# A change to a kernel

A Trainium2 kernel in Tile for eight cores. Each change is traced through the code before it is run; then its result is given, and at the end why.

## The inputs

From the reference program:

~~~python
kernel_name = 'mk_adj_resnorm_d4_adj_r2_fe804f'
~~~

The reference program's inputs, by name, type and shape, before any split over the cores:

~~~text
x: bfloat16 [4096, 128]
adj: bfloat16 [4096, 4096]
L0_gnn_W: bfloat16 [128, 128]
L0_gnn_b: bfloat16 [128]
L1_gnn_gat_W: bfloat16 [3, 128, 128]
L1_gnn_gat_a: bfloat16 [3, 256, 1]
L1_gnn_edge_Wih: bfloat16 [384, 128]
L1_gnn_edge_Whh: bfloat16 [384, 128]
L1_gnn_edge_bih: bfloat16 [384]
L1_gnn_edge_bhh: bfloat16 [384]
L1_gnn_node_Wih: bfloat16 [384, 128]
L1_gnn_node_Whh: bfloat16 [384, 128]
L1_gnn_node_bih: bfloat16 [384]
L1_gnn_node_bhh: bfloat16 [384]
L2_gnn_W: bfloat16 [128, 128]
L2_gnn_bias: bfloat16 [128]
L2_gnn_b: bfloat16 [1]
L3_gnn_evals: bfloat16 [4096]
L3_gnn_t: bfloat16 [1]
~~~

## The kernel

This version passes the check below. Parts that the changes do not touch are left out, as marked.

~~~python
import math
import concourse.bass as bass
import concourse.tile as tile
from concourse import mybir
from concourse.kernels.custom_comms import mesh
AF = mybir.ActivationFunctionType
ALU = mybir.AluOpType
AX = mybir.AxisListType
BF = mybir.dt.bfloat16
F32 = mybir.dt.float32
I32 = mybir.dt.int32
RG = [list(range(8))]
G = 32
DELTA = 136.0
SHIFT = 68.0
HEAD = 10.0
COVER = G * DELTA - HEAD - 2.0
EPS = 1e-5
def input_shard_spec():
    return {}
ENG = mybir.EngineType
class K:
# ... lines 23 to 29 stand in the diff
    va = k.small.tile([128, 2, n, 2], F32, tag="l_va", name="l_va")
    rs = k.small.tile([128, 2, n, 2], F32, tag="l_rs", name="l_rs")
    t = {}
    def stats(*qs):
        st = {}
        for q in qs:
            t[q] = make(q)
        for q in qs:
            st[q] = k.small.tile([128, 6], F32, tag="l_st", name="l_st")
            nc.vector.bn_stats(st[q][:], t[q])
        for q in qs:
            nc.vector.bn_aggr(mv[:, q, :], st[q][:])
    def power(i):
        v = mv[:, 2 * i:2 * i + 2, 1]
        nc.vector.tensor_scalar(va[:, i, 0, :], v, EPS, None, ALU.add)
        if extra:
            nc.vector.tensor_scalar(va[:, i, 1, :], v, extra, None, ALU.mult)
        nc.gpsimd.tensor_tensor(rs[:, i], va[:, i], k.mhalf[:, 0:2 * n].rearrange("p (a b) -> p a b", a=n), ALU.pow)
# ... lines 48 to 65 stand in the diff
    a = [k.psa.tile([128, 128], F32, tag="a", name=name) for _ in range(2)]
    b = k.psw.tile([128, 2, 512], F32, tag="w", name=name)
    return [a[0][:], a[1][:], b[:, 0, 0:128], b[:, 1, 0:128]]
def warm(k, rhs, n):
    t = k.psa.tile([128, 512], F32, tag="a", name="warm")
    for _ in range(n):
        k.nc.tensor.matmul(t[:], k.idn[:], rhs, start=True, stop=True)
def transpose_weights(k, dst, src, n, eng=None):
    nc = k.nc
    pt = k.psw.tile([128, n, 128], BF, tag="w", name="ptw")
    for i in range(n):
        nc.tensor.transpose(pt[:, i, :], src[:, i, :], k.idn[:])
# ... lines 78 to 81 left out
def plan_attention(chains):
    share = {"D": 0.31, "A": 0.41, "P": 0.28}
    acc = {"D": 0.3, "A": 0.1, "P": 0.0}
    how = []
    for u in range(48):
        for x in acc:
            acc[x] += share[x]
        if u >= 45:
            acc["P"] -= 1.0
        best = max(acc, key=acc.get)
        acc[best] -= 1.0
        how.append(best)
    lat, switch = 0.13, 0.11
    best = None
    for need in (1, 2, 3):
        for limit in (6, 8):
# ... lines 98 to 104 stand in the diff
                t = free["PE"]
                fs = sorted(slots)
                ready = [x for x in queue["num"] if x[0] <= t]
                nf = sum(s <= t for s in fs) if nxt < 48 and nxt - done < limit else 0
                if nf and (cfg == "sel" or nf >= need or not ready):
                    cand.append((t, 0, "PE", "sel", nxt))
                elif ready:
                    cand.append((t, 0, "PE", "num", min(ready)[1]))
                else:
                    if queue["num"]:
                        x = min(queue["num"])
                        cand.append((max(t, x[0]), 0, "PE", "num", x[1]))
# ... lines 117 to 125 left out
                t, _, e, kind, u = min(cand)
                if kind == "x":
                    _, d, fn = chains[u][pos[u]]
# ... lines 129 to 150 left out
                else:
# ... lines 152 to 154 left out
                    if kind != "copy":
                        queue["num"].append((t + d + lat, u, "num"))
                    else:
                        queue["DVE" if how[u] == "A" else "Pool"].append((t + d + lat, u, how[u]))
                    if kind in ("copy", "D"):
                        slots.append(t + d + lat)
            end = max(free.values())
            if best is None or end < best[0]:
                best = (end, need, limit, evs)
    evs = sorted(best[3], key=lambda x: x[0])
    ends = {}
    for _, kind, u in evs:
# ... lines 167 to 187 stand in the diff
        v = slice(256 * i, 256 * i + 256)
        n = T["n"]
        return v, T["r"][:, v], T["h"][:, v], T["z"][:, v], T["m"][:, v], n[:, v], T["pn"][:, 0, v]
    def m1(i):
        v, r, h, z, m, n, p = half(i)
        nc.vector.scalar_tensor_tensor(m, r, 1.0, h, ALU.add, ALU.mult)
    def m2(i):
        v, r, h, z, m, n, p = half(i)
        nc.vector.tensor_tensor(m, p, m, ALU.add)
# ... lines 197 to 199 left out
    def d1(i):
        v, r, h, z, m, n, p = half(i)
        if add is not None:
            nc.gpsimd.tensor_tensor(h, n, add[:, v], ALU.add)
        nc.vector.tensor_tensor(m, hT[:, v], n, ALU.subtract)
    def d2(i):
        v, r, h, z, m, n, p = half(i)
        nc.vector.scalar_tensor_tensor(m, z, 1.0, m, ALU.add, ALU.mult)
# ... lines 208 to 217 stand in the diff
        ("DVE", 0.34, lambda: m2(0)),
        ("DVE", 0.34, lambda: m2(1)),
        ("ACT", 0.4, lambda: n1(0)),
        ("ACT", 0.4, lambda: n1(1)),
    ]
    for f in (d1, d2, d3):
        steps += [("DVE", 0.34, lambda f=f: f(0)), ("DVE", 0.34, lambda f=f: f(1))]
    return steps
def make_h0(k, w0, xl, b0):
    nc = k.nc
    w0t = k.big.tile([128, 128], BF, name="w0t")
    transpose_weights(k, w0t[:], w0, 1)
    xlT = k.big.tile([128, 512], BF, name="xlT")
    transpose_weights(k, xlT[:], xl, 4, nc.scalar)
    h0 = k.big.tile([128, 4, 128], F32, tag="h0", name="h0")
    ph = k.psw.tile([128, 4, 128], F32, tag="w", name="ph")
    for q in range(4):
        nc.tensor.matmul(ph[:, q, :], xlT[:, q * 128:(q + 1) * 128], w0t[:], start=True, stop=True)
    nc.vector.tensor_tensor(h0[:], ph[:], b0[:].unsqueeze(1).to_broadcast([128, 4, 128]), ALU.add)
    return h0
# ... lines 238 to 249 left out
        k.tc, k.nc, k.big, k.work, k.small, k.psw, k.psa, k.ph = tc, nc, big, work, small, psw, psa, ph
        body(k, ins, outs[0])
def body(k, ins, out):
    tc, nc, big, work, small, psw, psa = k.tc, k.nc, k.big, k.work, k.small, k.psw, k.psa
    adj, x = ins["adj"], ins["x"]
    pid = nc.partition_id()
    idn = big.tile([128, 128], BF, name="idn")
    k.idn = idn
# ... lines 258 to 262 left out
    nidn = big.tile([128, 128], BF, name="nidn")
    nc.vector.tensor_scalar(nidn[:], idn[:], -1.0, 1.0, ALU.mult, ALU.add)
    k.nidn = nidn
# ... lines 266 to 276 left out
    step = big.tile([96, 3, 4, G], BF, name="step")
    stepb = big.tile([96, 3, 4, G], BF, name="stepb")
    step96 = big.tile([96, 96], BF, name="step96")
    hsel = big.tile([96, 3], F32, name="hsel")
    w0 = big.tile([128, 1, 128], BF, name="w0")
    nc.scalar.dma_start(out=w0[:, 0, :], in_=ins["L0_gnn_W"][:, :])
# ... lines 283 to 288 stand in the diff
    ars = []
    for j in range(8):
# ... lines 291 to 298 stand in the diff
        nc.sync.dma_start(out=t[:], in_=ins["L1_gnn_" + nm][:, :].rearrange("(g o) i -> o g i", g=3))
        wsrc[nm] = t
    gw = big.tile([128, 3, 128], BF, name="gw")
    nc.sync.dma_start(out=gw[:], in_=ins["L1_gnn_gat_W"][:, :, :].rearrange("h i o -> i h o"))
# ... lines 303 to 310 left out
    nc.sync.dma_start(out=b2[:], in_=ins["L2_gnn_bias"][:].unsqueeze(0).to_broadcast([128, 128]))
# ... lines 312 to 330 left out
    ra = big.tile([7, 4], F32, name="ra")
    rb = big.tile([7, 4], F32, name="rb")
    for t, b in ((ra, 0), (rb, 3)):
        nc.gpsimd.memset(t[:], 1.0)
        nc.gpsimd.affine_select(t[:], t[:], pattern=[[1, 4]], compare_op=ALU.is_equal, fill=0.0, base=b, channel_multiplier=-1)
    nc.vector.tensor_tensor(ra[:], ra[:], rb[:], ALU.add)
    lev = big.tile([128, 3, G], F32, name="lev")
    levi = big.tile([128, 3, G], I32, name="levi")
    nc.gpsimd.iota(levi[:], pattern=[[0, 3], [1, G]], base=0, channel_multiplier=0)
    nc.vector.tensor_scalar(lev[:], levi[:], -DELTA, HEAD, ALU.mult, ALU.add)
    i24 = big.tile([24, 12], BF, name="i24")
    i24b = big.tile([24, 12], BF, name="i24b")
    for t, b in ((i24, 0), (i24b, -12)):
        nc.gpsimd.memset(t[:], 1.0)
        nc.gpsimd.affine_select(t[:], t[:], pattern=[[-1, 12]], compare_op=ALU.is_equal, fill=0.0, base=b, channel_multiplier=1)
# ... lines 346 to 372 stand in the diff
        nc.vector.tensor_reduce(rs[:], prs[:], axis=AX.X, op=ALU.add)
        nc.vector.tensor_scalar(rs[:], rs[:], 1.0, 1e-30, ALU.add, ALU.max)
        rr = big.tile([128, 4], F32, name="rr")
# ... lines 376 to 387 stand in the diff
            transpose_weights(k, t[:], wsrc[nm], 3)
            wt[nm] = t
        w2t = big.tile([128, 128], BF, name="w2t")
        transpose_weights(k, w2t[:], w2, 1)
        gwT = big.tile([128, 384], BF, name="gwT")
        transpose_weights(k, gwT[:], gw, 3)
        pb = psa.tile([128, 12], BF, tag="a", name="pb")
        nc.tensor.transpose(pb[:], bb[:], idn[0:12, 0:12])
# ... lines 396 to 399 left out
        nc.vector.tensor_tensor(bhalf[:, :, 0:2], bTv[:, :, 0, 0:2], bTv[:, :, 1, 0:2], ALU.add)
        nc.vector.tensor_copy(bhalf[:, :, 2:3], bTv[:, :, 1, 2:3])
        nc.vector.tensor_scalar(bhalf[:], bhalf[:], 0.5, None, ALU.mult)
        gb = [{"r": bhalf[:, i, 0:1], "z": bhalf[:, i, 1:2], "hn": bhalf[:, i, 2:3], "in": bT[:, 6 * i + 2:6 * i + 3]} for i in range(2)]
        b8 = small.tile([128, 1], F32, name="b8")
# ... lines 405 to 410 stand in the diff
        uv = big.tile([128, 2, 3], F32, name="uv")
        nc.vector.tensor_copy(uv[:], pu[:].rearrange("p h s -> p s h"))
        for j in range(8):
            junk = k.ph.tile([128, 2, 512], BF, tag="junk", name="junk", bufs=2, offset=32768)
            for q in range(2):
                nc.scalar.activation(junk[:], ars[j][:, 2 * q:2 * q + 2, :], AF.Relu, scale=-1.0, accum_out=negp[:, 2 * j + q:2 * j + q + 1])
        dv = big.tile([128, 4], F32, name="dv")
        dj = big.tile([128, 4, 128], BF, name="dj")
        def own(t, q):
            return t[:, bass.ds(pid * 4 + q, 1), q * 128:(q + 1) * 128]
        for q in range(4):
            nc.vector.tensor_tensor(own(mk, q), own(mk, q), nidn[:].unsqueeze(1), ALU.mult)
# ... lines 423 to 425 left out
        x1b = big.tile([128, 4, 128], BF, name="x1b")
# ... lines 427 to 430 left out
        for part in (order[:16], order[16:]):
            for q in range(4):
                for c in part:
                    nc.tensor.matmul(pas[q], at[:, c, q * 128:(q + 1) * 128], yt(c), start=False, stop=(c == 31))
        x1T = big.tile([128, 512], F32, tag="x1T", name="x1T")
        x1Tb = big.tile([128, 512], BF, name="x1Tb")
        px = psw.tile([128, 512], F32, tag="w", name="px")
        pf = psw.tile([128, 4, 6], F32, tag="w", name="pf")
        def make(q):
            t = work.tile([128, 128], F32, tag="pre", name="pre", bufs=4)
            nc.vector.scalar_tensor_tensor(t[:], pas[q], rr[:, q:q + 1], xl[:, q, :], ALU.mult, ALU.add)
            return t[:]
# ... lines 443 to 459 stand in the diff
        ng = small.tile([128, 1], F32, name="ng")
        nc.vector.reduce_sum(ng[:], negp[:], axis=AX.X)
        eloc = big.tile([128, 4, 4], F32, name="eloc")
        nc.vector.tensor_scalar(eloc[:, :, 3], ng[:].to_broadcast([128, 4]), 0.0, 1e30, ALU.is_gt, ALU.mult)
        pe = psa.tile([128, 4, 2, 3], F32, tag="a", name="pe")
        for q in range(4):
            for c in range(32):
                nc.tensor.matmul(pe[:, q, :, :], mk[:, c, q * 128:(q + 1) * 128], ffv[:, c, :, 0:3], start=(c == 0), stop=(c == 31))
        es = small.tile([128, 4, 3], F32, name="es")
        es1 = small.tile([128, 4, 3], F32, name="es1")
        nc.vector.tensor_copy(es1[:], pe[:, :, 1, :])
        nc.vector.tensor_tensor(es[:], pe[:, :, 0, :], es1[:], ALU.add)
# ... lines 472 to 483 stand in the diff
        nc.vector.tensor_reduce(st7[:, 0:3], egv.rearrange("p c h -> p h c"), axis=AX.X, op=ALU.max)
        nc.vector.tensor_reduce(st7[:, 3:6], egv.rearrange("p c h -> p h c"), axis=AX.X, op=ALU.min, negate=True)
# ... lines 486 to 499 stand in the diff
        U2 = k.ph.tile([128, 3, 32, G], BF, name="U2", offset=24576)
        UT = big.tile([128, 3, 8, 128], BF, name="UT")
# ... lines 502 to 508 stand in the diff
            for h in range(3):
# ... lines 510 to 539 stand in the diff
        for h in range(3):
            p = pot0[:] if h == 0 else pot[:, h - 1, :]
            nc.tensor.matmul(p, step[:, h, :, :].rearrange("p j g -> p (j g)"), Fl[:], start=True, stop=True)
        nc.vector.tensor_copy(OHT[:, 0, 0:256], pot0[:, 0:256])
        nc.scalar.copy(OHT[:, 0, 256:512], pot0[:, 256:512])
        nc.vector.tensor_copy(OHT[:, 1, :], pot[:, 0, :])
        nc.scalar.copy(OHT[:, 2, :], pot[:, 1, :])
        ac = big.tile([128, 32, 512], BF, tag="mkac", name="ac")
        acols = adj[:, bass.ds(pid * 512, 512)].rearrange("(k p q) c -> p k q c", p=128, q=4)
        for j in range(8):
            nc.sync.dma_start(out=ac[:, 4 * j:4 * j + 4, :], in_=acols[:, j, :, :])
        nrm = [big.tile([128, 512], BF, name=f"nrm{h}") for h in range(3)]
        OH1 = big.tile([96, 512], BF, name="OH1")
        ZO = big.tile([96, 512], F32, name="ZO")
        D = big.tile([128, 12], F32, name="D")
        rD = big.tile([128, 12], F32, name="rD")
        r24 = big.tile([128, 24], BF, name="r24")
# ... lines 557 to 562 stand in the diff
        nc.vector.tensor_tensor(ZO[:], z[:], OH1[:], ALU.mult)
        def x_pD():
            P["pD"] = psa.tile([128, 4, 3], F32, tag="a", name="pD")
            for q in range(4):
                nc.tensor.matmul(P["pD"][:, q, :], ZO[:, q * 128:(q + 1) * 128], hsel[:], start=True, stop=True)
        def x_D():
            nc.vector.tensor_scalar(D[:], P["pD"][:].rearrange("p q h -> p (q h)"), 1e-32, None, ALU.max)
            nc.vector.reciprocal(rD[:], D[:])
            nc.vector.scalar_tensor_tensor(rD[:], D[:], 1e-31, rD[:], ALU.is_gt, ALU.mult)
            nc.vector.tensor_copy(r24[:, 0:12], rD[:])
            nc.vector.tensor_tensor(r24[:, 12:24], rD[:], r24[:, 0:12], ALU.subtract)
        def x_prt():
            P["prt"] = psa.tile([24, 128], BF, tag="a", name="prt")
            nc.tensor.transpose(P["prt"][:], r24[:], idn[:])
        def x_prd(h):
            P["prd"] = psa.tile([128, 512], F32, tag="a", name="prd")
            for q in range(4):
                i = 3 * q + h
                nc.tensor.matmul(P["prd"][:, q * 128:(q + 1) * 128], i24[:, i:i + 1].to_broadcast([24, 128]), rDT[:], start=True, stop=True)
        norms = [
            ("PE", 0.6, x_pD),
            ("DVE", 0.6, x_D),
            ("PE", 0.1, x_prt),
            ("DVE", 0.1, lambda: nc.vector.tensor_copy(rDT[:], P["prt"][:])),
        ]
# ... lines 588 to 594 stand in the diff
            if kind == "x":
                u()
                continue
            h, m = divmod(u, 16)
            av = at[:, 2 * m:2 * m + 2, :]
            if kind == "sel":
                ess[u] = psw.tile([128, 2, 512], F32, tag="w", name="esel")
# ... lines 602 to 605 left out
            elif kind == "copy":
                ecs[u] = k.ph.tile([128, 2, 512], BF, tag="ec", name="ec", bufs=6, offset=20480)
                nc.scalar.copy(ecs[u][:], ess[u][:])
            elif kind == "num":
                first, last = ends[h]
                if u == first:
                    pnum[h] = psa.tile([128, 512], F32, tag="a", name="pnum")
                for i in range(2):
                    nc.tensor.matmul(pnum[h][:], x1t(2 * m + i), eas[u][:, i, :], start=(u == first and i == 0), stop=(u == last and i == 1))
                if u == last:
                    nc.vector.tensor_tensor(nrm[h][:], pnum[h][:], rdb[h][:], ALU.mult)
            else:
# ... lines 618 to 634 stand in the diff
        pxn = psa.tile([128, 512], BF, tag="a", name="pxn")
        xnT = big.tile([128, 512], BF, name="xnT")
        pg = psw.tile([128, 512], F32, tag="w", name="pg")
        for q in range(4):
            nc.tensor.transpose(pg[:, q * 128:(q + 1) * 128], no[:, q * 128:(q + 1) * 128], idf[:])
        def make(q):
            t = work.tile([128, 128], F32, tag="pre", name="pre", bufs=4)
            nc.vector.scalar_tensor_tensor(t[:], pg[:, q * 128:(q + 1) * 128], dv[:, q:q + 1], x1[:, q, :], ALU.mult, ALU.add)
            return t[:]
        late = []
        def emit(q, t, mean, rstd, rnorm):
            nc.vector.tensor_scalar(xn[:, q, :], t, mean, rnorm, ALU.subtract, ALU.mult)
            nc.tensor.transpose(pxn[:, q * 128:(q + 1) * 128], xn[:, q, :], idn[:])
            late.append(lambda: nc.vector.tensor_scalar(x2[:, q, :], t, mean, rstd, ALU.subtract, ALU.mult))
            if q % 2:
                nc.scalar.copy(xnT[:, q * 128 - 128:q * 128 + 128], pxn[:, q * 128 - 128:q * 128 + 128])
        layernorm4(k, make, emit, 128.0)
        xnTg = big.tile([128, 8, 512], BF, tag="gB", name="xnTg")
        gather(tc, xnTg[:], xnT[:])
        for q, fn in enumerate(late):
            fn()
            nc.scalar.copy(x2b[:, q, :], x2[:, q, :])
        x2g = big.tile([128, 8, 512], BF, tag="gA", name="x2g")
        gather(tc, x2g[:], x2b[:].rearrange("p q f -> p (q f)"))
        x2v = x2g[:].rearrange("p k (q f) -> p (k q) f", q=4)
        for q in range(4):
            nc.vector.tensor_tensor(own(at, q), own(at, q), dj[:, q, :].unsqueeze(1), ALU.add)
        x2p = big.tile([128, 4, 128], F32, name="x2p")
        nc.gpsimd.tensor_tensor(x2p[:], x2[:], b2[:].unsqueeze(1).to_broadcast([128, 4, 128]), ALU.add)
        coef = big.tile([128, 4], F32, name="coef")
        nc.scalar.activation(coef[:], ev[:], AF.Exp, scale=tef[:, 0:1])
        warm(k, xnT[:], 8)
# ... lines 667 to 692 left out
        po = psw.tile([128, 512], F32, tag="w", name="po")
        prd2 = psw.tile([128, 4], F32, tag="w", name="prd2")
        for i in range(2):
            v = slice(256 * i, 256 * i + 256)
            nc.vector.tensor_copy(pds[:, v], pd2[:, v])
# ... lines 698 to 703 stand in the diff
        x3 = big.tile([128, 4, 128], F32, name="x3")
        x3b = big.tile([128, 4, 128], BF, name="x3b")
        def make(q):
            t = work.tile([128, 128], F32, tag="pre", name="pre", bufs=4)
            nc.vector.scalar_tensor_tensor(t[:], po[:, q * 128:(q + 1) * 128], rd2[:, q:q + 1], x2p[:, q, :], ALU.mult, ALU.add)
            return t[:]
        late = []
# ... lines 711 to 718 stand in the diff
        acv = ac[:].rearrange("p c (r s) -> p c s r", s=4)
        warm(k, x3b[:].rearrange("p q f -> p (q f)"), 2)
        pss = four_banks(k, "ps")
        for part in (order[:16], order[16:]):
# ... lines 723 to 734 stand in the diff
        for part in (order[:16], order[16:]):
            for q in range(4):
                for c in part:
                    nc.tensor.matmul(pos[q], at[:, c, q * 128:(q + 1) * 128], wgt(c), start=(c == 0), stop=(c == 31))
        def make(q):
            t = work.tile([128, 128], F32, tag="pre", name="pre", bufs=4)
            nc.vector.tensor_tensor(t[:], pos[q], x3[:, q, :], ALU.add)
# ... lines 742 to 796 stand in the diff
                        eb = ph.tile([128, 2, CH], F32, tag="s_eb", name="s_eb", bufs=1, offset=8320)
                        for i in range(2):
                            nc.sync.dma_start(out=eb[:, i, :], in_=ed[3 * i + h, j * CH:(j + 1) * CH].unsqueeze(0).to_broadcast([128, CH]))
                        s0 = ph.tile([128, CH], F32, tag="s_s0", name="s_s0", bufs=1, offset=16512)
                        nc.vector.scalar_tensor_tensor(s0[:], a, 0.0, eb[:, 0, :], ALU.is_gt, ALU.mult)
                        nc.vector.scalar_tensor_tensor(eb[:, 1, :], a, 0.0, eb[:, 1, :], ALU.is_lt, ALU.mult)
                        nc.vector.tensor_tensor(s0[:], s0[:], eb[:, 1, :], ALU.add)
                        nc.vector.tensor_scalar(eb[:, 0, :], a, 0.0, -9e15, ALU.is_equal, ALU.mult)
                        nc.vector.tensor_tensor(s0[:], s0[:], eb[:, 0, :], ALU.add)
                        if step == 0:
                            nc.vector.reduce_max(mx[:, j:j + 1], s0[:], axis=AX.X)
                            continue
                        nc.scalar.activation(s0[:], s0[:], AF.Exp, bias=nm[:, 0:1], accum_out=sm[:, j:j + 1])
# ... lines 810 to 816 stand in the diff
                        nc.vector.tensor_copy(wT[:], pt[:])
                        for i in range(8):
                            c = 8 * j + i
                            nc.tensor.matmul(pr[:], wT[:, i, :], x1t(c), start=(c == 0), stop=(c == 31))
                    if step == 0:
                        nc.vector.tensor_reduce(nm[:], mx[:], axis=AX.X, op=ALU.max, negate=True)
                nc.vector.reduce_sum(rd[:], sm[:], axis=AX.X)
# ... lines 824 to 829 stand in the diff
~~~

## The check

Each version is built for the chip and then run in the instruction-level simulator with its race detector on. The run must end, and the outputs must be finite and agree with the reference within bounds. A version can fail by a data race, a semaphore race, a deadlock, NaN or inf, wrong values, a read of memory that it has not written, or a refusal by the build. The simulator fills memory that was never written with NaN and refuses most reads of bytes that still belong to an earlier tile. Tile gives a tile its slot at its first write; tiles of one tag take their slots in the order in which the code first writes them, while other ready work may be reordered; a deadlock over slots is found when the kernel is built. The race detector takes semaphore waits and drains, with what follows from them, as order. Queue order serves between TensorE's matmuls and transposes, except in the row-tile case below; on another engine it does not order a compute instruction's write after an earlier compute instruction's read, whatever the distance. It also counts as data races, when nothing orders them, two engines on one PSUM bank and 32-partition quadrant, reads included; two matmuls from different row tiles of one tiling mode into one bank and quadrant; and two Pool instructions in which different Q7 cores both read or both write the same 16 partitions, the cores being counted from each operand's start partition. A wait on an engine's compute instruction covers its earlier compute instructions. Most reads of SBUF or PSUM bytes last written under another tensor's name are refused, padding included.

## Change 1, to the kernel above

~~~diff
--- before.py
+++ after.py
@@ -23,7 +23,7 @@
     pass
 def gather(tc, out, inp, pat="R p f -> S p R f"):
     mesh.tile_mesh_allgather_device(tc, out, inp, pat, replica_groups=RG)
-def layernorm4(k, make, emit, extra=None):
+def layernorm4(k, make, emit, extra=None, sent=None):
     nc = k.nc
     n = 2 if extra else 1
     mv = k.small.tile([128, 4, 2], F32, tag="l_mv", name="l_mv")
@@ -48,18 +48,23 @@
     def out(*qs):
         for q in qs:
             emit(q, t[q], mv[:, q, 0:1], *[rs[:, q // 2, j, q % 2:q % 2 + 1] for j in range(n)])
+    sent = sent or (lambda i: None)
     stats(0, 1)
     power(0)
-    stats(2)
+    stats(2, 3)
+    power(1)
     out(0, 1)
-    stats(3)
-    power(1)
+    sent(0)
     out(2, 3)
-def gather_halves(k, tag, src, name):
-    g = k.big.tile([128, 2, 8, 256], BF, tag=tag, name=name)
-    for i in range(2):
-        gather(k.tc, g[:, i], src[:, 2 * i:2 * i + 2, :].rearrange("p q f -> p (q f)"))
-    return lambda c: g[:, (c % 4) // 2, c // 4, (c % 2) * 128:(c % 2) * 128 + 128]
+    sent(1)
+class Halves:
+    def __init__(self, k, tag, src, name):
+        self.k, self.src = k, src
+        self.g = k.big.tile([128, 2, 8, 256], BF, tag=tag, name=name)
+    def send(self, i):
+        gather(self.k.tc, self.g[:, i], self.src[:, 2 * i:2 * i + 2, :].rearrange("p q f -> p (q f)"))
+    def __call__(self, c):
+        return self.g[:, (c % 4) // 2, c // 4, (c % 2) * 128:(c % 2) * 128 + 128]
 def half_order():
     return [4 * kk + q for half in range(2) for kk in range(8) for q in (2 * half, 2 * half + 1)]
 def four_banks(k, name):
@@ -98,7 +103,7 @@
             free = {"PE": 0.0, "ACT": 0.0, "DVE": 0.0, "Pool": 0.0}
             slots = [0.0] * 3
             queue = {"ACT": [], "DVE": [], "Pool": [], "num": []}
-            pos, at_ = [0] * len(chains), [0.0] * len(chains)
+            pos, at_ = [0] * len(chains), [2.2, 0.5]
             nxt, done, cfg, evs = 0, 0, "num", []
             while done < 48 or any(p < len(c) for p, c in zip(pos, chains)):
                 cand = []
@@ -167,21 +172,24 @@
         if kind == "num":
             ends[u // 16] = (ends.get(u // 16, (u, u))[0], u)
     return [e[1:] for e in evs], ends
-def gru(k, sT, hT, wih, whh, b, dst, add=None):
+def gru(k, parts, hT, whh, b, dst, add=None):
     nc, work = k.nc, k.work
     T = {}
-    def mm():
+    def mm_h():
         prz = T["prz"] = k.psw.tile([128, 2, 512], F32, tag="w", name="prz")
         pn = T["pn"] = k.psw.tile([128, 2, 512], F32, tag="w", name="pn")
         nc.tensor.matmul(pn[:, 1, :], whh[:, 256:384], hT, start=True, stop=True)
         for g in range(2):
             nc.tensor.matmul(prz[:, g, :], whh[:, g * 128:(g + 1) * 128], hT, start=True, stop=False)
-        for g in range(2):
-            nc.tensor.matmul(prz[:, g, :], wih[:, g * 128:(g + 1) * 128], sT, start=False, stop=True)
-        nc.tensor.matmul(pn[:, 0, :], wih[:, 256:384], sT, start=True, stop=True)
         for nm in ("h", "r", "z", "m", "n"):
             T[nm] = work.tile([128, 512], F32, tag="g_" + nm, name="g_" + nm, bufs=1)
         T["s"] = T["h"] if add is not None else T["n"]
+    def mm_i(i):
+        w, s = parts[i]
+        last = i == len(parts) - 1
+        for g in range(2):
+            nc.tensor.matmul(T["prz"][:, g, :], w[:, g * 128:(g + 1) * 128], s, start=False, stop=last)
+        nc.tensor.matmul(T["pn"][:, 0, :], w[:, 256:384], s, start=(i == 0), stop=last)
     def act(dst_, src, fn, bias, scale=1.0):
         return lambda: nc.scalar.activation(T[dst_][:], src(), fn, bias=bias, scale=scale)
     def half(i):
@@ -208,10 +216,10 @@
     def d3(i):
         v, r, h, z, m, n, p = half(i)
         nc.vector.scalar_tensor_tensor(dst[:, v], m, 0.5, T["s"][:, v], ALU.mult, ALU.add)
-    steps = [
-        ("PE", 2.1, mm),
+    steps = [("PE", 0.9, mm_h), ("ACT", 0.57, act("h", lambda: T["pn"][:, 1, :], AF.Identity, b["hn"], 0.5))]
+    steps += [("PE", 0.9, lambda i=i: mm_i(i)) for i in range(len(parts))]
+    steps += [
         ("ACT", 0.57, act("r", lambda: T["prz"][:, 0, :], AF.Tanh, b["r"], 0.5)),
-        ("ACT", 0.57, act("h", lambda: T["pn"][:, 1, :], AF.Identity, b["hn"], 0.5)),
         ("DVE", 0.34, lambda: m1(0)),
         ("DVE", 0.34, lambda: m1(1)),
         ("ACT", 0.57, act("z", lambda: T["prz"][:, 1, :], AF.Tanh, b["z"], 0.5)),
@@ -283,6 +291,7 @@
     b0 = big.tile([128, 128], BF, name="b0")
     nc.scalar.dma_start(out=b0[:], in_=ins["L0_gnn_b"][:].unsqueeze(0).to_broadcast([128, 128]))
     xl = big.tile([128, 4, 128], BF, name="xl")
+    nc.sync.dma_start(out=xl[:], in_=x[bass.ds(pid * 512, 512), :].rearrange("(p q) f -> p q f", q=4))
     at = big.tile([128, 32, 512], BF, name="at")
     negp = big.tile([128, 16], F32, name="negp")
     arows = adj[bass.ds(pid * 512, 512), :].rearrange("(p q) c -> p q c", q=4)
@@ -291,8 +300,6 @@
         ar = k.ph.tile([128, 4, 512], BF, tag="ar", name="ar", bufs=8, offset=0)
         nc.sync.dma_start(out=ar[:], in_=arows[:, :, j * 512:(j + 1) * 512])
         ars.append(ar)
-        if j == 1:
-            nc.sync.dma_start(out=xl[:], in_=x[bass.ds(pid * 512, 512), :].rearrange("(p q) f -> p q f", q=4))
     wsrc = {}
     for nm in ("edge_Wih", "edge_Whh", "node_Wih", "node_Whh"):
         t = big.tile([128, 3, 128], BF, name="s_" + nm)
@@ -346,27 +353,32 @@
     nc.vector.tensor_tensor(i24[:], i24[:], i24b[:], ALU.add)
     wz = big.tile([128, 512], BF, tag="Fl", name="wz")
     nc.vector.memset(wz[:], 0.0)
-    warm(k, wz[:], 9)
+    def ordered():
+        return tc.manual_schedule(engines={ENG.PE, ENG.DVE, ENG.Activation, ENG.Pool})
     prs = psa.tile([128, 4, 8], F32, tag="a", name="prs")
     mk = big.tile([128, 32, 512], BF, tag="mkac", name="mk")
-    for j in range(8):
-        ar = ars[j]
-        pt = psw.tile([128, 4, 512], BF, tag="w", name="pt")
-        arv = ar[:].rearrange("p q (c s) -> p q s c", s=4)
-        for s in range(4):
-            for q in range(4):
-                nc.tensor.transpose(pt[:, s, q * 128:(q + 1) * 128], arv[:, q, s, :], idn[:])
-        nc.vector.tensor_copy(at[:, 4 * j:4 * j + 2, :], pt[:, 0:2, :])
-        nc.scalar.copy(at[:, 4 * j + 2:4 * j + 4, :], pt[:, 2:4, :])
+    def sums(j):
         for q in range(4):
             for s in range(4):
                 nc.tensor.matmul(prs[:, q, j:j + 1], at[:, 4 * j + s, q * 128:(q + 1) * 128], onesb[:, 0:1], start=(s == 0), stop=(s == 3))
-        if j == 2:
-            h0 = make_h0(k, w0, xl, b0)
-    for j in range(16):
-        nc.vector.tensor_scalar(mk[:, 2 * j:2 * j + 2, :], at[:, 2 * j:2 * j + 2, :], 0.0, None, ALU.is_gt)
-    def ordered():
-        return tc.manual_schedule(engines={ENG.PE, ENG.DVE, ENG.Activation, ENG.Pool})
+        for i in (2 * j, 2 * j + 1):
+            nc.vector.tensor_scalar(mk[:, 2 * i:2 * i + 2, :], at[:, 2 * i:2 * i + 2, :], 0.0, None, ALU.is_gt)
+    with ordered():
+        warm(k, wz[:], 3)
+        h0 = make_h0(k, w0, xl, b0)
+        for j in range(8):
+            ar = ars[j]
+            pt = psw.tile([128, 4, 512], BF, tag="w", name="pt")
+            arv = ar[:].rearrange("p q (c s) -> p q s c", s=4)
+            for s in range(4):
+                for q in range(4):
+                    nc.tensor.transpose(pt[:, s, q * 128:(q + 1) * 128], arv[:, q, s, :], idn[:])
+            nc.vector.tensor_copy(at[:, 4 * j:4 * j + 2, :], pt[:, 0:2, :])
+            nc.scalar.copy(at[:, 4 * j + 2:4 * j + 4, :], pt[:, 2:4, :])
+            if j >= 2:
+                sums(j - 2)
+        sums(6)
+        sums(7)
     order = half_order()
     with ordered():
         rs = big.tile([128, 4], F32, name="rs")
@@ -376,12 +388,13 @@
         nc.gpsimd.tensor_tensor(rr[:], rs[:], mhalf[:], ALU.pow)
         nc.vector.scalar_tensor_tensor(rr[:], rs[:], 2e-30, rr[:], ALU.is_gt, ALU.mult)
         yl = big.tile([128, 4, 128], BF, name="yl")
-        for q in (0, 2, 1, 3):
-            if q < 2:
+        yt = Halves(k, "gA", yl, "yg")
+        for q in range(4):
+            if q % 2:
+                nc.scalar.mul(yl[:, q, :], h0[:, q, :], rr[:, q:q + 1])
+                yt.send(q // 2)
+            else:
                 nc.vector.tensor_scalar(yl[:, q, :], h0[:, q, :], rr[:, q:q + 1], None, ALU.mult)
-            else:
-                nc.scalar.mul(yl[:, q, :], h0[:, q, :], rr[:, q:q + 1])
-        yt = gather_halves(k, "gA", yl, "yg")
         wt = {}
         for nm in ("edge_Wih", "edge_Whh", "node_Wih", "node_Whh"):
             t = big.tile([128, 384], BF, name="t_" + nm)
@@ -405,6 +418,11 @@
         nc.vector.tensor_scalar(b8[:], sc2[:, 0:1], 0.125, None, ALU.mult)
         tef = small.tile([128, 1], F32, name="tef")
         nc.vector.tensor_scalar(tef[:], sc2[:, 1:2], 1e-8, -1.0, ALU.max, ALU.mult)
+        wg3 = [big.tile([128, 384], BF, name=f"wg{h}") for h in range(3)]
+        for h in range(3):
+            p = psw.tile([128, 384], F32, tag="w", name="pwg")
+            nc.tensor.matmul(p[:], gwT[:, h * 128:(h + 1) * 128], wt["node_Wih"][:], start=True, stop=True)
+            nc.vector.tensor_scalar(wg3[h][:], p[:], 1.0 / 3.0, None, ALU.mult)
         pu = psa.tile([128, 3, 2], F32, tag="a", name="pu")
         for h in range(3):
             nc.tensor.matmul(pu[:, h, :], gwT[:, h * 128:(h + 1) * 128], ga[:, h, :], start=True, stop=True)
@@ -443,17 +461,21 @@
         def emit(q, t, mean, rstd):
             nc.vector.tensor_scalar(x1[:, q, :], t, mean, rstd, ALU.subtract, ALU.mult)
             nc.tensor.transpose(px[:, q * 128:(q + 1) * 128], x1[:, q, :], idf[:])
-            nc.scalar.copy(x1T[:, q * 128:(q + 1) * 128], px[:, q * 128:(q + 1) * 128])
-            nc.tensor.matmul(pf[:, q, :], x1T[:, q * 128:(q + 1) * 128], uv[:].rearrange("p s h -> p (s h)"), start=True, stop=True)
             nc.gpsimd.tensor_copy(x1b[:, q, :], x1[:, q, :])
-        layernorm4(k, make, emit)
+        def sent(i):
+            v = slice(256 * i, 256 * i + 256)
+            nc.vector.tensor_copy(x1T[:, v], px[:, v])
+            for q in (2 * i, 2 * i + 1):
+                nc.tensor.matmul(pf[:, q, :], x1T[:, q * 128:(q + 1) * 128], uv[:].rearrange("p s h -> p (s h)"), start=True, stop=True)
+        layernorm4(k, make, emit, sent=sent)
         ff = big.tile([128, 4, 12], BF, name="ff")
         nc.vector.tensor_copy(ff[:, :, 0:6], pf[:])
         nc.vector.tensor_tensor(ff[:, :, 6:12], pf[:], ff[:, :, 0:6], ALU.subtract)
         ffg = big.tile([128, 8, 48], BF, name="ffg")
         gather(tc, ffg[:], ff[:].rearrange("p q f -> p (q f)"))
         ffv = ffg[:].rearrange("p k (q s u) -> p (k q) s u", q=4, s=2)
-        x1t = gather_halves(k, "gB", x1b, "x1g")
+        x1t = Halves(k, "gB", x1b, "x1g")
+        x1t.send(0)
         nc.scalar.copy(x1Tb[:], x1T[:])
         for q in range(4):
             nc.vector.tensor_tensor(own(at, q), own(at, q), nidn[:].unsqueeze(1), ALU.mult)
@@ -472,12 +494,13 @@
         nc.vector.scalar_tensor_tensor(eloc[:, :, 0:3], es[:], 0.2, es[:], ALU.mult, ALU.max)
         eg = big.tile([128, 8, 16], F32, name="eg")
         gather(tc, eg[:], eloc[:].rearrange("p q h -> p (q h)"))
+        x1t.send(1)
         pns = psa.tile([128, 512], F32, tag="a", name="pns")
         def support(a, b):
             for i in range(a, b):
                 c = order[i]
                 nc.tensor.matmul(pns[:], x1t(c), at[:, c, :], start=(i == 0), stop=(i == 31))
-        support(0, 12)
+        support(0, 6)
         ega = eg[:].rearrange("p k (q h) -> p (k q) h", q=4)
         egv = ega[:, :, 0:3]
         st7 = small.tile([128, 7], F32, name="st7")
@@ -486,14 +509,14 @@
         nc.vector.tensor_reduce(st7[:, 6:7], ega[:, :, 3], axis=AX.X, op=ALU.max)
         p7 = psw.tile([7, 128], F32, tag="w", name="p7")
         nc.tensor.transpose(p7[:], st7[:], idf[:])
-        support(12, 15)
+        support(6, 9)
         c7 = small.tile([7, 1], F32, name="c7")
         nc.vector.tensor_reduce(c7[:], p7[:], axis=AX.X, op=ALU.max)
         c7b = big.tile([7, 128], F32, name="c7b")
         nc.vector.tensor_copy(c7b[:], c7[:].to_broadcast([7, 128]))
         pT = psw.tile([128, 96], F32, tag="w", name="pT")
         nc.tensor.matmul(pT[:], c7b[:], sel7[:], start=True, stop=True)
-        support(15, 32)
+        support(9, 32)
         T = big.tile([128, 3, G], F32, name="T")
         nc.vector.tensor_tensor(T[:], pT[:].rearrange("p (h g) -> p h g", h=3), lev[:], ALU.add)
         U = k.ph.tile([128, 32, 3, G], BF, name="U", offset=30720)
@@ -502,7 +525,7 @@
         z = psa.tile([96, 512], F32, tag="a", name="z")
         nsT = big.tile([128, 512], BF, name="nsT")
         egr = big.tile([128, 512], F32, tag="h0", name="eo")
-        edge = gru(k, nsT[:], x1Tb[:], wt["edge_Wih"], wt["edge_Whh"], gb[0], egr[:])
+        edge = gru(k, [(wt["edge_Wih"], nsT[:])], x1Tb[:], wt["edge_Whh"], gb[0], egr[:])
         t4 = T[:].unsqueeze(1).to_broadcast([128, 4, 3, G])
         def put(m):
             p = psw.tile([128, 3, 128], BF, tag="w", name="put")
@@ -510,30 +533,30 @@
                 nc.tensor.transpose(p[:, h, :], U2[:, h, 4 * m:4 * m + 4, :].rearrange("p c g -> p (c g)"), idn[:])
             nc.scalar.copy(UT[:, :, m, :], p[:])
         for m in range(8):
-            ud = work.tile([128, 4, 3, G], F32, tag="ud", name="ud")
+            ud = work.tile([128, 4, 3, G], F32, tag="ud", name="ud", bufs=3)
             e4 = egv[:, 4 * m:4 * m + 4, :].unsqueeze(3).to_broadcast([128, 4, 3, G])
             nc.vector.tensor_tensor(ud[:], e4, t4, ALU.subtract)
             nc.vector.tensor_scalar(ud[:], ud[:], 0.0, None, ALU.min)
             nc.scalar.activation(U[:, 4 * m:4 * m + 4], ud[:], AF.Exp, bias=shiftc[:, 0:1])
             nc.gpsimd.tensor_copy(U2[:, :, 4 * m:4 * m + 4, :], U[:, 4 * m:4 * m + 4].rearrange("p c h g -> p h c g"))
+        nc.vector.tensor_copy(nsT[:], pns[:])
+        for m in range(8):
             for c in range(4 * m, 4 * m + 4):
                 nc.tensor.matmul(z[:], U[:, c].rearrange("p h g -> p (h g)"), mk[:, c, :], start=(c == 0), stop=(c == 31))
             if m == 1:
-                nc.vector.tensor_copy(nsT[:], pns[:])
-                pfl = psw.tile([1, 4], F32, tag="w", name="pfl")
-                nc.tensor.matmul(pfl[:], c7[:], ra[:], start=True, stop=True)
-                flf = small.tile([1, 1], F32, name="flf")
-                nc.vector.tensor_reduce(flf[:], pfl[:], axis=AX.X, op=ALU.max)
-                fli = big.tile([1, 1], I32, name="fli")
-                nc.vector.tensor_scalar(fli[:], flf[:], COVER, None, ALU.is_gt)
-            if m >= 2:
-                put(m - 2)
-                for _, _, fn in edge[3 * m - 6:3 * m - 3]:
-                    fn()
-        put(6)
-        put(7)
+                edge[0][2]()
+                edge[1][2]()
+            if m == 3:
+                for st in edge[2:7]:
+                    st[2]()
+            if m >= 4:
+                put(m - 4)
         Fl = big.tile([96, 512], BF, tag="Fl", name="Fl")
         nc.vector.tensor_scalar(Fl[:], z[:], 0.99 * math.exp(SHIFT), None, ALU.is_lt)
+        for m in range(4, 8):
+            put(m)
+        pfl = psw.tile([1, 4], F32, tag="w", name="pfl")
+        nc.tensor.matmul(pfl[:], c7[:], ra[:], start=True, stop=True)
         OHT = big.tile([128, 3, 512], BF, name="OHT")
         pot0 = psa.tile([128, 512], F32, tag="a", name="pot0")
         pot = psw.tile([128, 2, 512], F32, tag="w", name="pot")
@@ -557,6 +580,10 @@
         rDT = big.tile([24, 128], BF, name="rDT")
         rdb = [big.tile([128, 512], F32, name=f"rdb{h}") for h in range(3)]
         P = {}
+        flf = small.tile([1, 1], F32, name="flf")
+        nc.vector.tensor_reduce(flf[:], pfl[:], axis=AX.X, op=ALU.max)
+        fli = big.tile([1, 1], I32, name="fli")
+        nc.vector.tensor_scalar(fli[:], flf[:], COVER, None, ALU.is_gt)
         poh = psa.tile([96, 512], F32, tag="a", name="poh")
         nc.tensor.matmul(poh[:], step96[:], Fl[:], start=True, stop=True)
         nc.scalar.copy(OH1[:], poh[:])
@@ -588,7 +615,7 @@
         for h in range(3):
             norms.append(("PE", 0.3, lambda h=h: x_prd(h)))
             norms.append(("ACT", 0.48, lambda h=h: nc.scalar.copy(rdb[h][:], P["prd"][:])))
-        evs, ends = plan_attention([norms])
+        evs, ends = plan_attention([norms, edge[7:]])
         pnum, ess, ecs, eas = {}, {}, {}, {}
         pend = []
         for kind, u in evs:
@@ -618,17 +645,14 @@
                 eas[u] = k.ph.tile([128, 2, 512], BF, tag="ea", name="ea", bufs=10, offset=0)
                 eng = nc.gpsimd if kind == "P" else nc.vector
                 eng.tensor_tensor(eas[u][:], ess[u][:] if kind == "D" else ecs[u][:], av, ALU.mult)
+        no = big.tile([128, 512], F32, tag="x1T", name="no")
+        node = gru(k, [(wg3[h], nrm[h][:]) for h in range(3)], x1Tb[:], wt["node_Whh"], gb[1], no[:], egr[:])
+        node[0][2]()
+        node[1][2]()
     slow_path(k, ins, fli, x1t, ffv, nrm, pid)
     with ordered():
-        pes = psa.tile([128, 512], F32, tag="a", name="pes")
-        for h in range(3):
-            nc.tensor.matmul(pes[:], gw[:, h, :], nrm[h][:], start=(h == 0), stop=(h == 2))
-        esT = big.tile([128, 512], BF, name="esT")
-        nc.scalar.mul(esT[:, 0:256], pes[:, 0:256], 1.0 / 3.0)
-        nc.vector.tensor_scalar(esT[:, 256:512], pes[:, 256:512], 1.0 / 3.0, None, ALU.mult)
-        no = big.tile([128, 512], F32, tag="x1T", name="no")
-        for _, _, fn in gru(k, esT[:], x1Tb[:], wt["node_Wih"], wt["node_Whh"], gb[1], no[:], egr[:]):
-            fn()
+        for st in node[2:]:
+            st[2]()
         x2 = big.tile([128, 4, 128], F32, name="x2")
         x2b = big.tile([128, 4, 128], BF, name="x2b")
         xn = big.tile([128, 4, 128], BF, name="xn")
@@ -698,6 +722,7 @@
             nc.scalar.copy(n2[:, v], pn2[:, v])
         for q in range(4):
             nc.tensor.matmul(po[:, q * 128:(q + 1) * 128], n2[:, q * 128:(q + 1) * 128], w2t[:], start=True, stop=True)
+        for q in range(4):
             nc.tensor.matmul(prd2[:, q:q + 1], pds[:, q * 128:(q + 1) * 128], c32[:, 0:1], start=True, stop=True)
         rd2 = big.tile([128, 4], F32, name="rd2")
         nc.vector.reciprocal(rd2[:], prd2[:])
@@ -711,8 +736,8 @@
         def emit(q, t, mean, rstd):
             nc.vector.tensor_scalar(x3b[:, q, :], t, mean, rstd, ALU.subtract, ALU.mult)
             late.append(lambda: nc.vector.tensor_scalar(x3[:, q, :], t, mean, rstd, ALU.subtract, ALU.mult))
-        layernorm4(k, make, emit)
-        x3t = gather_halves(k, "gB", x3b, "x3g")
+        x3t = Halves(k, "gB", x3b, "x3g")
+        layernorm4(k, make, emit, sent=x3t.send)
         for fn in late:
             fn()
         wl = big.tile([128, 4, 128], BF, name="wl")
@@ -723,12 +748,13 @@
             for q in range(4):
                 for c in part:
                     nc.tensor.matmul(pss[q], acv[:, c, q, :], x3t(c), start=(c == 0), stop=(c == 31))
+        wgt = Halves(k, "gA", wl, "wg")
         for q in range(4):
             if q % 2:
                 nc.scalar.mul(wl[:, q, :], pss[q], coef[:, q:q + 1])
+                wgt.send(q // 2)
             else:
                 nc.vector.tensor_scalar(wl[:, q, :], pss[q], coef[:, q:q + 1], None, ALU.mult)
-        wgt = gather_halves(k, "gA", wl, "wg")
         warm(k, wl[:].rearrange("p q f -> p (q f)"), 2)
         x4 = big.tile([128, 4, 128], BF, name="x4")
         pos = four_banks(k, "po3")
@@ -742,55 +768,60 @@
             return t[:]
         def emit(q, t, mean, rstd):
             nc.vector.tensor_scalar(x4[:, q, :], t, mean, rstd, ALU.subtract, ALU.mult)
-        layernorm4(k, make, emit)
         og = big.tile([128, 2, 8, 256], BF, tag="gB", name="og")
         ov = out[:, :].rearrange("(k p h q) f -> p h k (q f)", p=128, h=2, q=2)
-        for i in range(2):
+        def sent(i):
             gather(tc, og[:, i], x4[:, 2 * i:2 * i + 2, :].rearrange("p q f -> p (q f)"))
             nc.sync.dma_start(out=ov[:, i], in_=og[:, i])
+        layernorm4(k, make, emit, sent=sent)
 def slow_path(k, ins, fli, x1t, ffv, nrm, pid):
     tc, nc, ph = k.tc, k.nc, k.ph
     adj = ins["adj"]
     flag = nc.values_load(fli[0:1, 0:1], min_val=0, max_val=1)
     CH = 1024
-    with tc.If(flag != 0), tc.tile_pool(name="slowd", bufs=1, space=bass.MemoryType.DRAM) as dp:
+    with tc.If(flag != 0, preferred_fallthrough_block=False), tc.tile_pool(name="slowd", bufs=1, space=bass.MemoryType.DRAM) as dp:
         fd = dp.tile([6, 4096], F32, name="fd")
         ed = dp.tile([6, 4096], F32, name="ed")
+        pt = k.psw.tile([128, 8, 128], BF, tag="w", name="s_pt")
+        pr = k.psa.tile([128, 128], F32, tag="a", name="s_pr")
+        po = k.psa.tile([128, 128], BF, tag="a", name="s_po")
         fs = ph.tile([128, 6, 32], F32, name="s_fs", offset=0)
         nc.vector.tensor_tensor(fs[:], ffv[:, :, 0, :].rearrange("p c u -> p u c"), ffv[:, :, 1, :].rearrange("p c u -> p u c"), ALU.add)
         for s in range(6):
             nc.sync.dma_start(out=fd[s, :].rearrange("(k p q) -> p k q", p=128, q=4), in_=fs[:, s, :].rearrange("p (k q) -> p k q", q=4))
-        pos = ph.tile([128, 6, 32], F32, name="s_pos", offset=768)
-        neg = ph.tile([128, 6, 32], F32, name="s_neg", offset=1536)
+        pos = ph.tile([128, 6 * 32], F32, name="s_pos", offset=768)
+        neg = ph.tile([128, 6 * 32], F32, name="s_neg", offset=1536)
         rows = adj[:, :].rearrange("(p t) c -> p t c", t=32)
-        for s in range(6):
+        with tc.For_i(0, 6) as s:
             fb = ph.tile([128, 4096], F32, tag="s_fb", name="s_fb", bufs=1, offset=2304)
-            nc.sync.dma_start(out=fb[:], in_=fd[s, :].unsqueeze(0).to_broadcast([128, 4096]))
-            for t in range(32):
+            nc.sync.dma_start(out=fb[:], in_=fd[bass.ds(s, 1), :].to_broadcast([128, 4096]))
+            with tc.For_i(0, 32) as t:
                 ar = ph.tile([128, 4096], BF, tag="s_ar", name="s_ar", bufs=1, offset=18688)
-                nc.sync.dma_start(out=ar[:], in_=rows[:, t, :])
-                nc.gpsimd.affine_select(ar[:], ar[:], pattern=[[1, 4096]], compare_op=ALU.not_equal, fill=0.0, base=-t, channel_multiplier=-32)
+                nc.sync.dma_start(out=ar[:], in_=rows[:, bass.ds(t, 1), :].rearrange("p t c -> p (t c)"))
+                v = ar[:].rearrange("p (c t) -> p t c", t=32)[:, bass.ds(t, 1), :]
+                nc.vector.tensor_tensor(v, v, k.nidn[:].unsqueeze(1), ALU.mult)
                 for op, acc in ((ALU.is_gt, pos), (ALU.is_lt, neg)):
                     jk = ph.tile([128, 4096], BF, tag="s_jk", name="s_jk", bufs=1, offset=26880)
-                    nc.vector.scalar_tensor_tensor(jk[:], ar[:], 0.0, fb[:], op, ALU.mult, accum_out=acc[:, s, t:t + 1])
+                    nc.vector.scalar_tensor_tensor(jk[:], ar[:], 0.0, fb[:], op, ALU.mult, accum_out=acc[:, bass.ds(s * 32 + t, 1)])
+        pv = pos[:].rearrange("p (s t) -> p s t", t=32)
+        nv = neg[:].rearrange("p (s t) -> p s t", t=32)
         ee = ph.tile([128, 6, 32], F32, name="s_ee", offset=2304)
-        nc.vector.tensor_tensor(ee[:, 0:3, :], pos[:, 0:3, :], neg[:, 3:6, :], ALU.add)
-        nc.vector.tensor_tensor(ee[:, 3:6, :], neg[:, 0:3, :], pos[:, 3:6, :], ALU.add)
+        nc.vector.tensor_tensor(ee[:, 0:3, :], pv[:, 0:3, :], nv[:, 3:6, :], ALU.add)
+        nc.vector.tensor_tensor(ee[:, 3:6, :], nv[:, 0:3, :], pv[:, 3:6, :], ALU.add)
         nc.vector.scalar_tensor_tensor(ee[:], ee[:], 0.2, ee[:], ALU.mult, ALU.max)
         for s in range(6):
             nc.sync.dma_start(out=ed[s, :].rearrange("(p t) -> p t", t=32), in_=ee[:, s, :])
         own = adj[bass.ds(pid * 512, 512), :].rearrange("(p q) c -> p q c", q=4)
-        for q in range(4):
+        with tc.For_i(0, 4) as q:
             ar = ph.tile([128, 4096], BF, tag="s_ar2", name="s_ar2", bufs=1, offset=0)
-            nc.sync.dma_start(out=ar[:], in_=own[:, q, :])
-            v = ar[:].rearrange("p (k c s) -> p k s c", c=128, s=4)[:, bass.ds(pid, 1), q, :]
-            nc.vector.tensor_tensor(v, v, k.nidn[:].unsqueeze(1), ALU.mult)
+            nc.sync.dma_start(out=ar[:], in_=own[:, bass.ds(q, 1), :].rearrange("p q c -> p (q c)"))
+            v = ar[:].rearrange("p (k c s) -> p k s c", c=128, s=4)[:, bass.ds(pid, 1), bass.ds(q, 1), :]
+            nc.vector.tensor_tensor(v, v, k.nidn[:].unsqueeze(1).unsqueeze(1), ALU.mult)
             for h in range(3):
                 mx = ph.tile([128, 4], F32, tag="s_mx", name="s_mx", bufs=1, offset=8192)
                 sm = ph.tile([128, 4], F32, tag="s_sm", name="s_sm", bufs=1, offset=8224)
                 nm = ph.tile([128, 1], F32, tag="s_nm", name="s_nm", bufs=1, offset=8256)
                 rd = ph.tile([128, 1], F32, tag="s_rd", name="s_rd", bufs=1, offset=8288)
-                pr = k.psa.tile([128, 128], F32, tag="a", name="s_pr")
                 for step in range(2):
                     for j in range(4):
                         a = ar[:, j * CH:(j + 1) * CH]
@@ -810,7 +841,6 @@
                         w = ph.tile([128, CH], BF, tag="s_w", name="s_w", bufs=1, offset=20608)
                         nc.vector.tensor_tensor(w[:], s0[:], a, ALU.mult)
                         wv = w[:].rearrange("p (k c s) -> p k s c", c=128, s=4)
-                        pt = k.psw.tile([128, 8, 128], BF, tag="w", name="s_pt")
                         for i in range(8):
                             nc.tensor.transpose(pt[:, i, :], wv[:, i // 4, i % 4, :], k.idn[:])
                         wT = ph.tile([128, 8, 128], BF, tag="s_wT", name="s_wT", bufs=1, offset=22656)
@@ -824,6 +854,5 @@
                 nc.vector.reciprocal(rd[:], rd[:])
                 o = ph.tile([128, 128], BF, tag="s_o", name="s_o", bufs=1, offset=24704)
                 nc.vector.tensor_scalar(o[:], pr[:], rd[:, 0:1], None, ALU.mult)
-                pt = k.psw.tile([128, 128], BF, tag="w", name="s_po")
-                nc.tensor.transpose(pt[:], o[:], k.idn[:])
-                nc.vector.tensor_copy(nrm[h][:, q * 128:(q + 1) * 128], pt[:])
+                nc.tensor.transpose(po[:], o[:], k.idn[:])
+                nc.vector.tensor_copy(nrm[h][:, bass.ds(q * 128, 128)], po[:])
~~~

### Trace

1. Hunks in order.
- `layernorm4`: gains `sent`, runs `stats(2, 3)` before `out(0, 1)`. `Halves` replaces `gather_halves` (tags gA, gB).
- `plan_attention`: start times `[2.2, 0.5]`.
- `gru`: split into `mm_h` and `mm_i` (psw tag "w", tiles `prz`, `pn`).
- Loads: the `xl` DMA moves ahead of the adjacency loads. First phase becomes `ordered()`, with `sums` two trips behind.
- `yl` is sent by halves; new `wg3` (three bf16 [128,384]) through psw `pwg`.
- x1: `x1T` is copied by DVE in halves; `x1t.send(1)` moves behind the eg gather; support splits become 6, 9, 32.
- U loop is split from the z loop; `ud` has bufs=3; edge steps and `put` move; `pfl` and `fli` move later.
- `edge[7:]` joins attention; `node[0:2]` goes before the slow path and `esT` goes away.
- Tail: prd2 loop split, x3/wl/x4 sent by halves. Slow path uses `For_i`, with PSUM tiles `s_pt`, `s_pr`, `s_po`.

2. `layernorm4`. `stats(0,1)` already holds two `l_st` tiles, and `stats(2,3)` holds two again after the first pair was aggregated. Four "pre" tiles have `bufs=4`. `out(0,1)` reads `rs[:, 0]` from `power(0)`, and `out(2,3)` reads `rs[:, 1]` from `power(1)`, which precedes it. No statistic is read before it is written.

3. `Halves`. Does each send follow its source? In `yl`, q=0 is written on DVE, q=1 on ACT, then `send(0)` reads `src[:, 0:2]`; q=2, q=3, then `send(1)`. `wl` has the same order. For x1, both sends follow `layernorm4`, which writes `x1b` in `emit`. For x3 and x4, `sent(0)` stands after `out(0,1)` and `sent(1)` after `out(2,3)`. The reader index is unchanged: chunk c=6 gives half 1, rank 1, column 0. `wgt` is built after x2g's last use in the code, and `og` after the pss matmuls that read x3g.

4. x1 support. `order[:16]` is half 0, so `support(0,6)` and `support(6,9)` read only `g[:, 0]`. `support(9,32)` reaches half 1 at i=16, and `send(1)` stands earlier. p7 and pT are other tiles, so the open pns group survives them.

5. First phase. `prs` is declared before `warm`, but its first write is in `sums(0)` at j=2, after `warm` and `make_h0`. Trip j=0 transposes and copies, j=2 adds `sums(0)`, j=7 adds `sums(5)`, then 6 and 7: all 8 are covered. `pt` is [128,4,512] bf16, 4 KiB: DVE reads bank 0 (s=0,1) and ACT bank 1 (s=2,3). Each prs column's group finishes before the next starts. The Trainium skill says `first_mm` clears bits and not data, so finished columns stay. `mk` of block j is made from `at` of block j after its copies, and before the later `own(at, q)` edits.

6. `x1T`. px is one bank; PE writes q=0,1, DVE reads columns 0:256, PE writes q=2,3. DVE and PE share that bank, a collision if unordered, but both name one tile and the framework serializes same-bank engine pairs. Each pf matmul reads columns just copied.

7. `wg3`. `gwT` block h is [o,i], so `p` = sum over o of gw[i,o]·Wih^T[o,m], shape [i,384], 1536 bytes in a bank. Then `mm_i` sums wg3[h].T @ nrm[h], equal to Wih·(mean of gw.T @ nrm). The factor 1/3 is applied once. `wt["node_Wih"]` and `gwT` are written above. Matmul operands are bf16 on both sides. Wrong values are not seen here, only a different rounding.

8. psw slots. The plan uses three (`slots = [0.0] * 3`). At m=1 `mm_h` takes `prz` and `pn`; p7 and pT have been read. `put(0)` at m=4 takes the third slot, freed by the ACT copy; `prz` frees after the z activation, `edge[6]`, emitted at m=3. Then `pfl` and `pot` join `pn`, three in all. `pot` is read by copies that precede the flf reduce on DVE, and that reduce waits only for `pfl`. No cycle.

9. Is there a cycle in attention? `pn` is freed by m2(0) and m2(1), chain 1 from time 0.5, while the plan thinks all three slots free. Shares by hand: u=0 D, u=1 A, u=2 P, u=3 A, u=4 D. esel0 and esel1 fit; esel2 may wait for m2(1). DVE work that could stand before m2(1) is D(0) and perhaps A(1), needing esel0 and esel1 alone; unit 2 goes to Pool. A deadlock needs A(3) or D(4) ahead of m2(1), though sel 3 needs a slot the plan frees only after an earlier unit. m2(1) is ready near 0.9, far earlier. The candidate tie keys are in lines left out, so this is strongly indicated rather than proved.

10. psa slots. z and pot0 are followed by poh, which waits for pot0's copies. Then pD, prt and prd pass one after another beside pnum, each consumed by the next chain step. The start 2.2 delays but does not reorder that chain.

11. `mm_h` opens `prz` with start=True, stop=False, and `mm_i` closes it. In node, 3 parts: start=False always on prz, stop at i=2; pn[:,0] starts at i=0. The r/z gates and pn halves occupy separate banks, so no `first_mm` clears another open group. The g_* tiles with bufs=1 are reused by node only after all edge steps are in `evs`. `T["h"]` is written by `node[1]` before m1.

12. z loop. All eight U blocks are written before z reads them; `nsT` is copied from pns before `mm_i` at m=3. `put(0..3)` at m=4..7 and `put(4..7)` afterwards cover UT. `fli` is written before `slow_path` loads it.

13. Slow path. psw holds node's prz and pn plus `s_pt`: three. psa holds `s_pr` and `s_po`: two, with pnum released. Diagonal: row 32p+t, column c=p at inner t, so `[:, bass.ds(t,1), :]` is [128,1,128] against `nidn[:].unsqueeze(1)`. `s*32+t` indexes 0..191 of 192. The two-index view is [128,1,1,128] on both sides. Whether `preferred_fallthrough_block` is accepted cannot be read from the printed lines.

14. Space. `wg3` adds 2304 bytes, one more `ud` at most 1536 if the default is two; `esT` returns 1024. The total cannot be formed from the printed lines.

15. Weighing. No certain fault is found. The riskiest access is esel2's slot while `pn` lives into attention; it closes on `at_ = ... [2.2, 0.5]`, which puts m2 early on DVE, before any unit that needs that slot. Next comes the build of the dynamic slow loops. The forecast is a pass, with deadlock as the leading alternative.

Verdict before the run: it passes the check (chance of passing: 70 in 100).

### Result

The version passed the check.

## Why change 1 passed

A near version deadlocked:

~~~text
concourse.bass_interp.DeadlockException: Deadlock detected!
Tile s_pt_1885 (needed by I-1754, BassTileConditionalBlock from kernel.py::789) is waiting for a slot of tag 'w' of pool 'psw' (bufs=3); only 2 of that tag's slots are held (by pn_1729, prz_1728), but this control-flow block can't start until as many are free as its body uses.
If the tiles on a line above must be live at the same time, raise bufs= for their tag or give some of them another tag.
Core 0, ins I-2361, InstMatmult from kernel.py::198 deadlocked waiting for instruction I-2003, InstTensorCopy from kernel.py::865 to complete in instruction I-2361
[cut]
~~~

From that version to this one (the hunks that bear on the fault; 11 others are left out):

~~~diff
--- before.py
+++ after.py
@@ -787,7 +780,10 @@
     flag = nc.values_load(fli[0:1, 0:1], min_val=0, max_val=1)
     CH = 1024
-    with tc.If(flag != 0), tc.tile_pool(name="slowd", bufs=1, space=bass.MemoryType.DRAM) as dp:
+    with tc.If(flag != 0, preferred_fallthrough_block=False), tc.tile_pool(name="slowd", bufs=1, space=bass.MemoryType.DRAM) as dp:
         fd = dp.tile([6, 4096], F32, name="fd")
         ed = dp.tile([6, 4096], F32, name="ed")
+        pt = k.psw.tile([128, 8, 128], BF, tag="w", name="s_pt")
+        pr = k.psa.tile([128, 128], F32, tag="a", name="s_pr")
+        po = k.psa.tile([128, 128], BF, tag="a", name="s_po")
         fs = ph.tile([128, 6, 32], F32, name="s_fs", offset=0)
         nc.vector.tensor_tensor(fs[:], ffv[:, :, 0, :].rearrange("p c u -> p u c"), ffv[:, :, 1, :].rearrange("p c u -> p u c"), ALU.add)
@@ -827,5 +823,4 @@
                 nm = ph.tile([128, 1], F32, tag="s_nm", name="s_nm", bufs=1, offset=8256)
                 rd = ph.tile([128, 1], F32, tag="s_rd", name="s_rd", bufs=1, offset=8288)
-                pr = k.psa.tile([128, 128], F32, tag="a", name="s_pr")
                 for step in range(2):
                     for j in range(4):
@@ -847,5 +842,4 @@
                         nc.vector.tensor_tensor(w[:], s0[:], a, ALU.mult)
                         wv = w[:].rearrange("p (k c s) -> p k s c", c=128, s=4)
-                        pt = k.psw.tile([128, 8, 128], BF, tag="w", name="s_pt")
                         for i in range(8):
                             nc.tensor.transpose(pt[:, i, :], wv[:, i // 4, i % 4, :], k.idn[:])
@@ -861,5 +855,4 @@
                 o = ph.tile([128, 128], BF, tag="s_o", name="s_o", bufs=1, offset=24704)
                 nc.vector.tensor_scalar(o[:], pr[:], rd[:, 0:1], None, ALU.mult)
-                pt = k.psw.tile([128, 128], BF, tag="w", name="s_po")
-                nc.tensor.transpose(pt[:], o[:], k.idn[:])
-                nc.vector.tensor_copy(nrm[h][:, bass.ds(q * 128, 128)], pt[:])
+                nc.tensor.transpose(po[:], o[:], k.idn[:])
+                nc.vector.tensor_copy(nrm[h][:, bass.ds(q * 128, 128)], po[:])
~~~

The weakest place is the slow-path block. `node[0][2]()` and `node[1][2]()` now run before `slow_path`. They leave `prz` and `pn` in two of the three `psw` slots of tag "w", and neither is freed until `node[2:]`. Those steps follow the block and read `nrm`, which the block rewrites.

By the near version's message, a control-flow block cannot start until as many slots are free as its body uses. There the body drew `s_pt` inside the j loop and `s_po` after it, both with tag "w", while one slot was free. The block waited for `prz` and `pn`. The matmul I-2361 waited for the copy I-2003 of line 865, which by the hunk that begins at line 861 is the block's copy into `nrm`.

Here the body has a single "w" tile, the hoisted `pt`, which fits the free slot. `pr` and `po` use tag "a" of `psa`, where the last `pnum` and `prd` are already read. The `bufs` of `psa` is in left-out lines, so the pass shows that the two fit.

How the builder counts repeated tiles of one name is not printed. The message sets the rule. It was found at build, so no program reached a chip. The earlier passing kernel had the same two "w" tiles, but its `gru` ran after `slow_path`, leaving all three slots free.

The trace in hindsight. The forecast was right. Step 13 decided it: "psw holds node's prz and pn plus `s_pt`: three" and `s_pr`, `s_po` two in `psa`. It did not state that the whole block waits for its slots, nor that `node[2:]` closes the cycle through `nrm`, and step 15 ranked the esel2 slot as riskiest instead. Recounted: `wg3` 2304 bytes, `ud` 1536, unit kinds D, A, P, A, D, indices 0 to 191. Steps 9 and 15 leaned on left-out plan lines, and step 3's claim on x2g's last use on lines 667 to 692. The pass settles, for the checker, that the attention order and the space hold and that the dynamic loops and `preferred_fallthrough_block` build. Whether the drawn inputs raise `flag`, and so run those loops, is not printed.

To carry over. When work that holds pool slots is moved ahead of a conditional block, count, per tag, the slots held across it plus those its body uses against `bufs`, and check whether the holders can only be freed by steps that wait for the block.
